# Group statistics of the last block gathered through the tensor engine and aggregated on the vector engine, with the first step's matmul units regrouped

A Trainium2 kernel in raw Bass, reviewed for correctness before it was run.

## The reference

~~~python
import numpy as np
import jax
import jax.numpy as jnp
def _softmax(x, axis=-1):
    return jax.nn.softmax(x, axis=axis)
def _gelu(x):
    return jax.nn.gelu(x, approximate=True)
def _silu(x):
    return jax.nn.silu(x)
def _sigmoid(x):
    return jax.nn.sigmoid(x)
def _layernorm(x, axis=-1, eps=1e-05):
    m = jnp.mean(x, axis=axis, keepdims=True)
    v = jnp.var(x, axis=axis, keepdims=True)
    return (x - m) / jnp.sqrt(v + eps)
def _scatter_add(tgt, idx, src, axis=0):
    return tgt.at[idx].add(src)
def _segment_sum(src, seg, n):
    return jax.ops.segment_sum(src, seg, n)
kernel_name = 'mk_conv_preact_d1_conv_nchw2048_r4_e35d4c'
def setup_inputs(seed: int=0):
    np.random.seed(seed)
    _w = jnp.asarray
    def _rec_inputs():
        import jax
        import jax.numpy as jnp
        _gk = jax.random.key(seed)
        x = -0.0004039 + 1 * jax.random.normal(jax.random.fold_in(_gk, 1), (4, 512, 32, 48), jnp.float32)
        return x
    x = _rec_inputs()
    def _L0_conv_setup():
        import jax, jax.numpy as jnp
        import numpy as np
        key = jax.random.key(seed)
        k1, k2, k3 = jax.random.split(key, 3)
        N, C, H, W = (4, 512, 32, 48)
        feature = jax.random.normal(k1, (N, C, H, W), dtype=jnp.float32)
        conv_w = jax.random.normal(k2, (C, C, 1, 9), dtype=jnp.float32) * 0.01
        conv_b = jax.random.normal(k3, (C,), dtype=jnp.float32) * 0.01
        prelu_a = jnp.asarray(0.25, dtype=jnp.float32)
        return {'feature': feature, 'conv_w': conv_w, 'conv_b': conv_b, 'prelu_a': prelu_a}
    _L0_conv_all = _L0_conv_setup()
    _L0_conv_in = {k: v for k, v in _L0_conv_all.items() if k in ('conv_w', 'conv_b', 'prelu_a')}
    del _L0_conv_all
    return {'x': x, 'L0_conv_conv_w': _L0_conv_in['conv_w'], 'L0_conv_conv_b': _L0_conv_in['conv_b'], 'L0_conv_prelu_a': _L0_conv_in['prelu_a']}
def reference(x, L0_conv_conv_w, L0_conv_conv_b, L0_conv_prelu_a):
    import jax
    import jax.numpy as jnp
    def _L0_conv_ref(feature, conv_w, conv_b, prelu_a):
        import jax, jax.numpy as jnp
        import numpy as np
        Wc = conv_w[:, :, 0, 4]
        def step(prev, x_i):
            y = jnp.einsum('oc,nch->noh', Wc, prev) + conv_b[None, :, None]
            y = jnp.where(y >= 0, y, prelu_a * y)
            cur = y + x_i
            return (cur, cur)
        x = jnp.moveaxis(feature, 3, 0)
        _, fwd_rest = jax.lax.scan(step, x[0], x[1:])
        fl = jnp.concatenate([x[0:1], fwd_rest], axis=0)
        _, bwd_rest = jax.lax.scan(step, fl[-1], fl[:-1], reverse=True)
        out = jnp.concatenate([bwd_rest, fl[-1:]], axis=0)
        return jnp.moveaxis(out, 0, 3)
    def _gn(v, G=32, eps=1e-05):
        B_, C_, H_, W_ = v.shape
        g = v.reshape(B_, G, C_ // G, H_, W_)
        m = jnp.mean(g, axis=(2, 3, 4), keepdims=True)
        s = jnp.var(g, axis=(2, 3, 4), keepdims=True)
        return ((g - m) / jnp.sqrt(s + eps)).reshape(v.shape)
    def _ln_c(v, eps=1e-06):
        m = jnp.mean(v, axis=1, keepdims=True)
        s = jnp.var(v, axis=1, keepdims=True)
        return (v - m) / jnp.sqrt(s + eps)
    def _ln_t(v, eps=1e-05):
        m = jnp.mean(v, axis=-1, keepdims=True)
        s = jnp.var(v, axis=-1, keepdims=True)
        return (v - m) / jnp.sqrt(s + eps)
    def _to_tokens(v):
        B_, C_, H_, W_ = v.shape
        return v.reshape(B_, C_, H_ * W_).transpose(0, 2, 1)
    def _from_tokens(t, like):
        B_, C_, H_, W_ = like.shape
        return t.transpose(0, 2, 1).reshape(B_, C_, H_, W_)
    x = x + _L0_conv_ref(_gn(x), L0_conv_conv_w, L0_conv_conv_b, L0_conv_prelu_a)
    return x
_drawn_inputs = setup_inputs
def setup_inputs(seed=0):
    import zlib
    import numpy as np
    out = dict(_drawn_inputs(seed))
    spreads = {}
    factors = {'L0_conv_conv_b': 8.0}
    for name, (base, spread) in spreads.items():
        noise = np.random.default_rng([zlib.crc32(name.encode()), seed]).standard_normal(out[name].shape)
        drawn = base * np.exp(spread * noise) if base else spread * noise
        out[name] = jnp.asarray(drawn.astype(out[name].dtype))
    for name, factor in factors.items():
        out[name] = (out[name] * factor).astype(out[name].dtype)
    return out
~~~

## The kernel before

This version passed the check below.

~~~python
from contextlib import ExitStack
import concourse.bass as bass
from concourse import mybir
ALU = mybir.AluOpType
ACT = mybir.ActivationFunctionType
F32 = mybir.dt.float32
P = 128
GROUP = 16
EPS = 1e-5
UNITS = [(0, 0), (0, 1), (0, 2), (0, 3), (1, 0), (1, 1), (1, 2), (2, 0), (3, 0),
         (2, 1), (3, 1), (2, 2), (3, 2), (1, 3), (2, 3), (3, 3)]
LAST_UNITS = [(0, 0), (0, 1), (0, 2), (0, 3), (1, 0), (1, 1), (2, 0), (3, 0), (2, 1), (3, 1),
              (1, 2), (2, 2), (3, 2), (1, 3), (2, 3), (3, 3)]
FIRST = [UNITS[:1], UNITS[1:]]
ORDER = [("part", 0), ("whole", 0), ("part", 1), ("part", 2), ("whole", 1), ("whole", 2), ("part", 3), ("whole", 3)]
PAIRS = {0: 1, 2: 3, 4: 5, 6: 7, 8: 9}
PIECES = {13: [16, 32], 14: [16, 16, 16], 15: [16, 16, 16]}
BY_ACT = {**{b: (0, 32) for b in range(0, 12, 2)}, 1: (0, 16), 12: (0, 16), 14: (0, 16), 15: (0, 16)}
LAST_ORDER = [(what, o) for o in range(4) for what in ("part", "whole")]
BATCHES = [(0, 0, 4), (1, 0, 4), (2, 0, 4), (3, 0, 3), (3, 3, 4)]
KEEP_UP = {(9, 0): 3, (10, 0): 3, (12, 0): 2, (13, 1): 3, (14, 1): 3, (15, 1): 1}
SPREAD = [16, 16, 16, 32, 16]
EARLY = 8
CHUNK = 4
APART = 3
OWN = 3
LATER = 10
AHEAD = 1
PER_STEP = [3, 3, 4, 3, 4, 3, 3]
def scan_program(nc, x, w, par, out):
    KT, _, N, W, H = x.shape
    COLS = N * H
    FEAT = KT * COLS
    C = KT * P
    FWD = W - 1
    STEPS = 2 * FWD
    NBLK = KT * N
    BLK = W * H
    UNIT = 16
    FULL = UNIT * H
    LAST = len(BATCHES) - 1
    assert KT == 4 and N == 4 and W == 48 and FEAT == FULL
    with ExitStack() as ctx:
        def sb(name, shape):
            return ctx.enter_context(nc.sbuf_tensor(name, shape, F32))
        def sem(name):
            return ctx.enter_context(nc.semaphore(name))
        xin = sb("xin", [P, KT, N, W, H])
        state = sb("state", [P, W, KT, COLS])
        w_t = sb("w_t", [P, KT, C])
        above = sb("above", [P, 2, KT, COLS])
        below = sb("below", [P, 2, KT, COLS])
        same_group = sb("same_group", [P, P])
        params = sb("params", [P, KT + 1])
        centre = sb("centre", [P, P])
        negative = sb("negative", [P, KT + 1])
        minus_half = sb("minus_half", [P, N])
        eps = sb("eps", [P, 1])
        bstat = sb("bstat", [P, NBLK, 10, 3])
        chan = sb("chan", [P, KT, N, 2])
        dev2 = sb("dev2", [P, KT, N])
        minus_shift = sb("minus_shift", [P, 1])
        off2 = sb("off2", [P, 1])
        zero_eps = sb("zero_eps", [P, 2])
        goff2 = sb("goff2", [P, 1])
        var_eps = sb("var_eps", [P, KT, N])
        mean = sb("mean", [P, KT, N])
        rstd = sb("rstd", [P, KT, N])
        psum = ctx.enter_context(nc.psum_tensor("psum", [P, 8, FULL], F32))
        idle = psum[:, 3, 0:P]
        def spread(t, bank, at):
            k, n0, n1 = BATCHES[t]
            size = (n1 - n0) * SPREAD[t]
            return psum[:, bank, at:at + 2 * size].rearrange("p (v n r) -> p v n r", v=2, n=n1 - n0)
        def gsums(t):
            return spread(t, 7 if t == LAST else 6, 0)
        def gmean(t):
            return gsums(t)[:, 0]
        def gvar(t):
            return gsums(t)[:, 1]
        def gdev(t):
            return spread(t, 4, P)[:, 0]
        gshift = spread(LAST, 5, 0)[:, 0]
        goffs2 = spread(LAST, 5, 0)[:, 1]
        def pieces(b):
            return PIECES.get(b, [W])
        x_loaded = [[sem(f"x_loaded{b}_{i}") for i in range(len(pieces(b)))] for b in range(NBLK)]
        w_loaded = [sem(f"w_loaded{k}") for k in range(KT)]
        for first, second in PAIRS.items():
            x_loaded[second] = x_loaded[first]
        params_loaded = sem("params_loaded")
        negated = sem("negated")
        counts_step = sem("counts_step")
        counts_set = sem("counts_set")
        group_step = sem("group_step")
        group_made = sem("group_made")
        act_step = sem("act_step")
        act_stats = sem("act_stats")
        stats_done = sem("stats_done")
        chan_done = sem("chan_done")
        dev_done = sem("dev_done")
        centre_step = sem("centre_step")
        centre_made = sem("centre_made")
        dev2_done = sem("dev2_done")
        gshift_done = sem("gshift_done")
        shift_kept = sem("shift_kept")
        gmean_done = sem("gmean_done")
        off2_done = sem("off2_done")
        goff2_done = sem("goff2_done")
        gvar_done = sem("gvar_done")
        var_done = sem("var_done")
        last_var_done = sem("last_var_done")
        mean_kept = sem("mean_kept")
        rstd_done = sem("rstd_done")
        centred = sem("centred")
        early_done = sem("early_done")
        own_centred = sem("own_centred")
        first_done = sem("first_done")
        norm_done = sem("norm_done")
        tile_done = sem("tile_done")
        above_done = sem("above_done")
        below_done = sem("below_done")
        part_done = sem("part_done")
        state_ready = sem("state_ready")
        out_ready = sem("out_ready")
        input_added = sem("input_added")
        early_stored = sem("early_stored")
        stored = sem("stored")
        SROW, XROW = W * FEAT, NBLK * BLK
        def reg(eng, value, low, high):
            return value if isinstance(value, int) else eng.snap(value, min_val=low, max_val=high)
        def ready(eng, ap):
            eng.lower_ap(ap)
            return ap
        def state_tile(eng, step, o):
            return bass.AP(state, reg(eng, step * FEAT + o * COLS, 0, SROW - COLS), [[SROW, P], [1, COLS]])
        def state_step(eng, step):
            return bass.AP(state, reg(eng, step * FEAT, 0, SROW - FEAT), [[SROW, P], [H, NBLK], [1, H]])
        def xin_step(eng, step):
            return bass.AP(xin, reg(eng, step * H, 0, BLK - H), [[XROW, P], [BLK, NBLK], [1, H]])
        def source(j, forward):
            return j if forward else j * -1 + STEPS
        def target(j, forward):
            return j + 1 if forward else j * -1 + (STEPS - 1)
        def loop(eng, first, last, body):
            n = (last - first) // 2
            if n > 1:
                with eng.Fori(0, n) as turn:
                    for u in range(2):
                        body(turn * 2 + (first + u), (first + u) % 2)
                first += 2 * n
            for j in range(first, last):
                body(j, j % 2)
        def units(b):
            found = []
            begin = 0
            mine = BY_ACT.get(b, (0, 0))
            for i, size in enumerate(pieces(b)):
                w0 = begin
                begin += size
                while w0 < begin:
                    by_act = w0 == mine[0] and mine[1] > 0
                    w1 = mine[1] if by_act else w0 + UNIT
                    assert w1 <= begin
                    found.append((w0, w1, i, by_act))
                    w0 = w1
            return found
        def record(b, i):
            return sum(1 if by_act else 2 for _, _, _, by_act in units(b)[:i])
        def x_part(b, w0, w1):
            return xin[:, b // N, b % N, w0:w1, :].rearrange("p w h -> p (w h)")
        act_blocks = sorted(BY_ACT)
        free = {step: state[:, W - step, :, :] for step in range(1, APART + 1)}
        block = ctx.enter_context(nc.Block())
        @block.sync
        def _(sp):
            for b in (b for b in range(NBLK) if b not in PAIRS.values()):
                n1 = (PAIRS[b] if b in PAIRS else b) % N + 1
                w0 = 0
                for i, size in enumerate(pieces(b)):
                    sp.dma_start(xin[:, b // N, b % N:n1, w0:w0 + size, :],
                                 x[b // N, :, b % N:n1, w0:w0 + size, :]).then_inc(x_loaded[b][i], 16)
                    w0 += size
            for k in range(KT):
                sp.dma_start(w_t[:, k, :], w[k * P:(k + 1) * P, :]).then_inc(w_loaded[k], 16)
            sp.dma_start(params[:, :], par[:, :]).then_inc(params_loaded, 16)
            for i in range(FWD):
                step = W - 1 - i
                sp.wait_ge(out_ready, i + 1)
                sp.dma_start(out[step], free[step] if step in free else state[:, step, :, :]).then_inc(
                    early_stored if i < APART else stored, 16)
            sp.wait_ge(state_ready, 4 * (STEPS - 1) + KT - 1)
            sp.dma_start(out[0, :, 0:KT - 1, :], state[:, 0, 0:KT - 1, :]).then_inc(stored, 16)
            sp.wait_ge(state_ready, 4 * STEPS)
            sp.dma_start(out[0, :, KT - 1, :], state[:, 0, KT - 1, :]).then_inc(stored, 16)
            sp.wait_ge(early_stored, 16 * APART)
            sp.wait_ge(stored, 16 * (FWD - APART + 2))
        @block.tensor
        def _(pe):
            def spread_over(t, values):
                k, n0, n1 = BATCHES[t]
                return values[:, k, n0:n1].unsqueeze(2).to_broadcast([P, n1 - n0, SPREAD[t]])
            def means_and_variances(t):
                k, n0, n1 = BATCHES[t]
                both = chan[:, k, n0:n1, :].rearrange("p n v -> p v n").unsqueeze(3)
                return both.to_broadcast([P, 2, n1 - n0, SPREAD[t]])
            def group_deviations(t):
                pe.wait_ge(chan_done, t + 1)
                nc.tensor.matmul(gdev(t), centre[:, :], spread_over(t, chan[:, :, :, 0]),
                                 start=True, stop=True).then_inc(dev_done, 1)
            def group_sums(t):
                k, n0, n1 = BATCHES[t]
                if 0 < t < LAST:
                    pe.wait_ge(var_done, t)
                return nc.tensor.matmul(gsums(t), same_group[:, :], means_and_variances(t), start=t < LAST, stop=t == LAST)
            def group_variances(t):
                pe.wait_ge(dev2_done, t + 1)
                nc.tensor.matmul(gvar(t), same_group[:, :], spread_over(t, dev2),
                                 start=False, stop=True).then_inc(gvar_done, 1)
            def last_shift():
                pe.wait_ge(act_step, len(act_blocks))
                first = bstat[:, NBLK - 1, 0, 1:2]
                nc.tensor.matmul(gshift, same_group[:, :], first.unsqueeze(2).to_broadcast([P, 1, SPREAD[LAST]]),
                                 start=True, stop=True).then_inc(gshift_done, 1)
            def last_begin():
                pe.wait_ge(counts_set, 6)
                begin = zero_eps[:, :].unsqueeze(2).unsqueeze(3).to_broadcast([P, 2, 1, SPREAD[LAST]])
                nc.tensor.matmul(gsums(LAST), same_group[:, :], begin, start=True, stop=False)
            def last_sums():
                pe.wait_ge(chan_done, LAST + 1)
                group_sums(LAST).then_inc(gmean_done, 1)
                pe.wait_ge(off2_done, 1)
                nc.tensor.matmul(goffs2, same_group[:, :], off2[:, :].unsqueeze(2).to_broadcast([P, 1, SPREAD[LAST]]),
                                 start=True, stop=True).then_inc(gvar_done, 1)
            def keep_up(b, i):
                pe.wait_ge(x_loaded[b][i], 16)
                with pe.Fori(0, KEEP_UP[b, i]):
                    for _ in range(2):
                        nc.tensor.matmul(idle, same_group[:, :], same_group[:, :], start=True, stop=True)
            def first_units(units):
                for k, o in units:
                    if o == 0:
                        pe.wait_ge(w_loaded[k], 16)
                        if k < KT - 1:
                            pe.wait_ge(early_done, k * (EARLY // CHUNK) + 1)
                        else:
                            pe.wait_ge(first_done, 1)
                    mm = nc.tensor.matmul(psum[:, o, 0:COLS], w_t[:, k, o * P:(o + 1) * P], state[:, 0, k, :],
                                          start=k == 0, stop=k == KT - 1)
                    if k == KT - 1:
                        mm.then_inc(tile_done, 1)
            pe.wait_ge(group_made, 1)
            pe.wait_ge(centre_made, 1)
            group_deviations(0)
            group_sums(0)
            group_variances(0)
            group_deviations(1)
            group_sums(1)
            keep_up(9, 0)
            group_variances(1)
            keep_up(10, 0)
            keep_up(12, 0)
            group_deviations(2)
            group_sums(2)
            group_variances(2)
            keep_up(13, 1)
            keep_up(14, 1)
            group_deviations(3)
            group_sums(3)
            last_shift()
            last_begin()
            group_variances(3)
            keep_up(15, 1)
            first_units(FIRST[0])
            last_sums()
            first_units(FIRST[1])
            def slot(forward, units=UNITS):
                def body(j, par):
                    xs = [ready(pe, state_tile(pe, source(j, forward), k)) for k in range(KT)]
                    before = [reg(pe, j * 4 + (k - 3), 1, 4 * STEPS) for k in range(KT)]
                    seen = set()
                    for k, o in units:
                        if k not in seen:
                            seen.add(k)
                            pe.wait_ge(state_ready, before[k])
                        mm = nc.tensor.matmul(psum[:, 4 * par + o, 0:COLS], w_t[:, k, o * P:(o + 1) * P],
                                              xs[k], start=k == 0, stop=k == 3)
                        if k == 3:
                            mm.then_inc(tile_done, 1)
                return body
            loop(pe, 1, FWD, slot(True))
            loop(pe, FWD, STEPS - 1, slot(False))
            slot(False, LAST_UNITS)(STEPS - 1, (STEPS - 1) % 2)
        @block.scalar
        def _(act):
            act.wait_ge(counts_set, 6)
            junk = state[:, W - 2:W, :, :].rearrange("p w k c -> p (w k c)")
            def act_unit(nth):
                b = act_blocks[nth]
                i, (w0, w1, piece, _) = next((i, u) for i, u in enumerate(units(b)) if u[3])
                return bstat[:, b, record(b, i), :], x_part(b, w0, w1), (w1 - w0) * H, x_loaded[b][piece]
            def unit_mean(nth):
                rec, part, size, loaded = act_unit(nth)
                act.wait_ge(loaded, 16)
                nc.scalar.activation(junk[:, 0:size], part, ACT.Identity, scale=1.0 / size,
                                     accum_out=rec[:, 1:2]).then_inc(act_step, 1)
            def unit_squares(nth):
                rec, part, size, _ = act_unit(nth)
                act.wait_ge(act_step, nth + 1)
                nc.scalar.activation(junk[:, 0:size], part, ACT.Square, scale=-1.0, bias=rec[:, 1:2],
                                     accum_out=rec[:, 2:3]).then_inc(act_stats, 1)
                act.wait_ge(act_stats, nth + 1)
            def unit_stats(nth):
                unit_mean(nth)
                unit_squares(nth)
            def square_deviations(t):
                k, n0, n1 = BATCHES[t]
                act.wait_ge(dev_done, t + 1)
                nc.scalar.activation(dev2[:, k, n0:n1], gdev(t)[:, :, 0], ACT.Square).then_inc(dev2_done, 1)
            def keep_mean(t):
                k, n0, n1 = BATCHES[t]
                nc.scalar.activation(mean[:, k, n0:n1], gmean(t)[:, :, 0], ACT.Identity).then_inc(mean_kept, 1)
            def group_values(t):
                k, n0, n1 = BATCHES[t]
                act.wait_ge(gvar_done, t + 1)
                nc.scalar.activation(var_eps[:, k, n0:n1], gvar(t)[:, :, 0], ACT.Identity,
                                     bias=eps[:, 0:1]).then_inc(var_done, 1)
                keep_mean(t)
            unit_stats(0)
            unit_stats(1)
            unit_stats(2)
            unit_stats(3)
            square_deviations(0)
            group_values(0)
            unit_stats(4)
            unit_stats(5)
            square_deviations(1)
            unit_mean(6)
            group_values(1)
            unit_squares(6)
            unit_stats(7)
            square_deviations(2)
            group_values(2)
            unit_stats(8)
            unit_mean(9)
            square_deviations(3)
            unit_squares(9)
            group_values(3)
            act.wait_ge(gshift_done, 1)
            nc.scalar.activation(minus_shift[:, :], gshift[:, :, 0], ACT.Identity, scale=-1.0).then_inc(shift_kept, 1)
            act.wait_ge(shift_kept, 1)
            act.wait_ge(chan_done, LAST + 1)
            nc.scalar.activation(off2[:, :], chan[:, KT - 1, N - 1:N, 0], ACT.Square,
                                 bias=minus_shift[:, :]).then_inc(off2_done, 1)
            act.wait_ge(gmean_done, 1)
            keep_mean(LAST)
            nc.scalar.activation(goff2[:, :], gmean(LAST)[:, :, 0], ACT.Square,
                                 bias=minus_shift[:, :]).then_inc(goff2_done, 1)
            act.wait_ge(params_loaded, 16)
            nc.scalar.mul(negative[:, :], params[:, :], -1.0).then_inc(negated, 1)
            act.wait_ge(negated, 1)
            def body(j, par):
                nth = [reg(act, j * 4 + (o + 1), 1, 4 * STEPS) for o in range(KT)]
                for o in range(KT):
                    act.wait_ge(tile_done, nth[o])
                    z = psum[:, 4 * par + o, 0:COLS]
                    nc.scalar.activation(above[:, par, o, :], z, ACT.Relu, bias=params[:, o:o + 1],
                                         scale=1.0).then_inc(above_done, 1)
                    nc.scalar.activation(below[:, par, o, :], z, ACT.Relu, bias=negative[:, o:o + 1],
                                         scale=-1.0).then_inc(below_done, 1)
            loop(act, 0, STEPS, body)
        @block.vector
        def _(dve):
            def unit_stats(b, i):
                w0, w1, piece, _ = units(b)[i]
                dve.wait_ge(x_loaded[b][piece], 16)
                return nc.vector.bn_stats(bstat[:, b, record(b, i):record(b, i) + 2, :].rearrange("p r v -> p (r v)"),
                                          x_part(b, w0, w1))
            def block_stats(b):
                for i, u in enumerate(units(b)):
                    if not u[3]:
                        last = unit_stats(b, i)
                last.then_inc(stats_done, 1)
            def channel_stats(b):
                dve.wait_ge(stats_done, b + 1)
                if b in act_blocks:
                    dve.wait_ge(act_stats, act_blocks.index(b) + 1)
                used = record(b, len(units(b)))
                return nc.vector.bn_aggr(chan[:, b // N, b % N, :],
                                         bstat[:, b, 0:used, :].rearrange("p r v -> p (r v)"))
            def normalise(n, k, w0, w1):
                return nc.vector.tensor_scalar(
                    state[:, w0:w1, k, n * H:(n + 1) * H], xin[:, k, n, w0:w1, :],
                    mean[:, k, n:n + 1], rstd[:, k, n:n + 1], ALU.subtract, ALU.mult)
            dve.wait_ge(counts_set, 6)
            for b in range(NBLK - 2):
                block_stats(b)
                if b % N != 0:
                    channel_stats(b - 1)
                if b % N == N - 1:
                    channel_stats(b).then_inc(chan_done, 1)
            b = NBLK - 1
            unit_stats(b - 1, 1)
            channel_stats(b - 2)
            unit_stats(b - 1, 2).then_inc(stats_done, 1)
            channel_stats(b - 1).then_inc(chan_done, 1)
            unit_stats(b, 1)
            unit_stats(b, 2).then_inc(stats_done, 1)
            channel_stats(b).then_inc(chan_done, 1)
            k, n = KT - 1, N - 1
            dve.wait_ge(gvar_done, LAST + 1)
            dve.wait_ge(goff2_done, 1)
            nc.vector.tensor_scalar(var_eps[:, k, n:N], gvar(LAST)[:, :, 0], goff2[:, :], goffs2[:, :, 0],
                                    ALU.subtract, ALU.add).then_inc(last_var_done, 1)
            def alike(values, w0, w1):
                return values[:, k, :].unsqueeze(1).unsqueeze(3).to_broadcast([P, w1 - w0, N, H])
            def own(w0, w1):
                return state[:, w0:w1, k, :].rearrange("p w (n h) -> p w n h", n=N)
            def own_subtract(w0, w1):
                nc.vector.tensor_tensor(own(w0, w1), xin[:, k, :, w0:w1, :].rearrange("p n w h -> p w n h"),
                                        alike(mean, w0, w1), ALU.subtract).then_inc(own_centred, 1)
            def own_multiply(w0, w1):
                return nc.vector.tensor_tensor(own(w0, w1), own(w0, w1), alike(rstd, w0, w1), ALU.mult)
            dve.wait_ge(mean_kept, LAST + 1)
            own_subtract(0, 1)
            own_subtract(1, OWN)
            dve.wait_ge(own_centred, 1)
            dve.wait_ge(rstd_done, LAST + 1)
            own_multiply(0, 1).then_inc(first_done, 1)
            dve.wait_ge(own_centred, 2)
            own_multiply(1, OWN)
            def slot(forward, order=ORDER):
                def body(j, par):
                    sts = [ready(dve, state_tile(dve, target(j, forward), o)) for o in range(KT)]
                    nth = [reg(dve, j * 4 + (o + 1), 1, 4 * STEPS) for o in range(KT)]
                    def part(o):
                        dve.wait_ge(above_done, nth[o])
                        nc.vector.tensor_tensor(sts[o], above[:, par, o, :], sts[o], ALU.add).then_inc(part_done, 1)
                    def whole(o):
                        dve.wait_ge(part_done, nth[o])
                        dve.wait_ge(below_done, nth[o])
                        nc.vector.scalar_tensor_tensor(sts[o], below[:, par, o, :], negative[:, KT:KT + 1], sts[o],
                                                       ALU.mult, ALU.add).then_inc(state_ready, 1)
                    for what, o in order:
                        (part if what == "part" else whole)(o)
                return body
            later = [(n, KT - 1, OWN, EARLY) for n in range(N)]
            later += [(n, KT - 2, CHUNK, EARLY) for n in range(N)]
            OWNED = len(later)
            later += [(n, k, w0, w0 + LATER) for w0 in range(EARLY, W, LATER) for k in range(KT) for n in range(N)]
            assert (W - EARLY) % LATER == 0
            done = [AHEAD]
            for j in range(len(later)):
                if done[-1] < len(later):
                    done.append(done[-1] + (PER_STEP[j] if j < len(PER_STEP) else 2))
            beside = len(done) - 1
            def normalise_more(first, last):
                for q, (n, k, w0, w1) in enumerate(later[first:last]):
                    ins = normalise(n, k, w0, w1)
                    if first + q in (N - 1, OWNED - 1) or first + q >= OWNED and (first + q + 1 - OWNED) % NBLK == 0:
                        ins.then_inc(norm_done, 1)
            normalise_more(0, AHEAD)
            dve.wait_ge(first_done, 1)
            dve.wait_ge(early_done, (KT - 2) * (EARLY // CHUNK) + 1)
            dve.wait_ge(negated, 1)
            for j in range(beside):
                if j + 1 == OWN:
                    assert done[j] >= N, "normalised too late"
                    dve.wait_ge(norm_done, 1)
                if j + 1 == CHUNK:
                    assert done[j] >= OWNED, "normalised too late"
                    dve.wait_ge(norm_done, 2)
                if j + 1 >= EARLY and (j + 1 - EARLY) % LATER == 0:
                    chunks = 1 + (j + 1 - EARLY) // LATER
                    assert done[j] >= OWNED + chunks * NBLK, "normalised too late"
                    dve.wait_ge(norm_done, 2 + chunks)
                slot(True)(j, j % 2)
                normalise_more(done[j], done[j + 1])
            dve.wait_ge(norm_done, 2 + (len(later) - OWNED) // NBLK)
            loop(dve, beside, FWD, slot(True))
            def add_input(step):
                place = ready(dve, state_step(dve, step))
                return nc.vector.tensor_tensor(place, place, ready(dve, xin_step(dve, step)), ALU.add)
            def slot_out(j, par):
                slot(False)(j, par)
                add_input(source(j, False)).then_inc(out_ready, 1)
            def add_apart(step):
                nc.vector.tensor_tensor(free[step].rearrange("p k (n h) -> p (k n) h", n=N), state_step(dve, step),
                                        xin_step(dve, step), ALU.add).then_inc(out_ready, 1)
            add_input(0).then_inc(input_added, 1)
            dve.wait_ge(input_added, 1)
            loop(dve, FWD, STEPS - APART, slot_out)
            dve.wait_ge(early_stored, 16 * APART)
            dve.wait_ge(state_ready, 4 * (STEPS - APART))
            add_apart(APART)
            for j in range(STEPS - APART, STEPS - 1):
                slot(False)(j, j % 2)
                dve.wait_ge(state_ready, 4 * (j + 1))
                add_apart(target(j, False))
            slot(False, LAST_ORDER)(STEPS - 1, (STEPS - 1) % 2)
        @block.gpsimd
        def _(pool):
            nc.gpsimd.memset(bstat[:, :, :, :], float(FULL)).then_inc(counts_step, 1)
            pool.wait_ge(counts_step, 1)
            nc.gpsimd.memset(bstat[:, 0:12:2, 0, 0:1], float(2 * FULL)).then_inc(counts_set, 2)
            nc.gpsimd.memset(minus_half[:, :], -0.5).then_inc(counts_set, 1)
            nc.gpsimd.memset(eps[:, :], EPS).then_inc(counts_set, 1)
            nc.gpsimd.memset(zero_eps[:, 0:1], 0.0).then_inc(counts_set, 1)
            nc.gpsimd.memset(zero_eps[:, 1:2], EPS).then_inc(counts_set, 1)
            groups = same_group[:, :].rearrange("p (a b) -> p a b", b=GROUP)
            nc.gpsimd.memset(same_group[:, :], 1.0 / GROUP).then_inc(group_step, 1)
            pool.wait_ge(group_step, 1)
            nc.gpsimd.affine_select(out=groups, in_=groups, compare_op=ALU.is_ge, fill=0.0, base=0,
                                    pattern=[[-GROUP, P // GROUP], [0, GROUP]],
                                    channel_multiplier=1).then_inc(group_step, 1)
            pool.wait_ge(group_step, 2)
            nc.gpsimd.affine_select(out=groups, in_=groups, compare_op=ALU.is_ge, fill=0.0, base=GROUP - 1,
                                    pattern=[[GROUP, P // GROUP], [0, GROUP]],
                                    channel_multiplier=-1).then_inc(group_made, 1)
            pool.wait_ge(group_made, 1)
            nc.gpsimd.tensor_scalar(centre[:, :], same_group[:, :], -1.0, None, ALU.mult).then_inc(centre_step, 1)
            pool.wait_ge(centre_step, 1)
            nc.gpsimd.affine_select(out=centre[:, :], in_=centre[:, :], compare_op=ALU.not_equal,
                                    fill=1.0 - 1.0 / GROUP, base=0, pattern=[[-1, P]],
                                    channel_multiplier=1).then_inc(centre_made, 1)
            pool.wait_ge(counts_set, 6)
            def scale(t):
                k, n0, n1 = BATCHES[t]
                pool.wait_ge(*((last_var_done, 1) if t == LAST else (var_done, t + 1)))
                nc.gpsimd.tensor_tensor(rstd[:, k, n0:n1], var_eps[:, k, n0:n1], minus_half[:, n0:n1],
                                        ALU.pow).then_inc(rstd_done, 1)
            def early(values, k, w0, w1):
                return values[:, k, :].unsqueeze(1).unsqueeze(3).to_broadcast([P, w1 - w0, N, H])
            def place(k, w0, w1):
                return state[:, w0:w1, k, :].rearrange("p w (n h) -> p w n h", n=N)
            def subtract(k, w0, w1):
                nc.gpsimd.tensor_tensor(place(k, w0, w1), xin[:, k, :, w0:w1, :].rearrange("p n w h -> p w n h"),
                                        early(mean, k, w0, w1), ALU.subtract).then_inc(centred, 1)
            def multiply(k, w0, w1, nth):
                pool.wait_ge(centred, nth)
                nc.gpsimd.tensor_tensor(place(k, w0, w1), place(k, w0, w1), early(rstd, k, w0, w1),
                                        ALU.mult).then_inc(early_done, 1)
            nth = 0
            for t in range(KT - 1):
                scale(t)
                pool.wait_ge(mean_kept, t + 1)
                pool.wait_ge(rstd_done, t + 1)
                for w0 in range(0, EARLY if t < KT - 2 else CHUNK, CHUNK):
                    subtract(t, w0, w0 + CHUNK)
                    nth += 1
                    multiply(t, w0, w0 + CHUNK, nth)
            scale(LAST - 1)
            scale(LAST)
def kernel(**inputs):
    import numpy as np
    import concourse.bacc as bacc
    from concourse.bass_utils import run_bass_kernel_spmd
    x = np.asarray(inputs["x"])
    N, C, H, W = x.shape
    KT = C // P
    taps = np.asarray(inputs["L0_conv_conv_w"])
    bias = np.asarray(inputs["L0_conv_conv_b"]).reshape(KT, P).T
    slope = np.broadcast_to(np.asarray(inputs["L0_conv_prelu_a"]).reshape(1, 1), (P, 1))
    arrays = {
        "in_x": x.reshape(N, KT, P, H, W).transpose(1, 2, 0, 4, 3),
        "in_w": taps[:, :, 0, taps.shape[3] // 2].T,
        "in_par": np.concatenate([bias, slope], axis=1),
    }
    arrays = {name: np.ascontiguousarray(a) for name, a in arrays.items()}
    nc = bacc.Bacc("TRN2", target_bir_lowering=False, num_devices=1, dynamic_dma_scratch_size=1024)
    aps = [nc.dram_tensor(name, a.shape, mybir.dt.from_np(a.dtype), kind="ExternalInput").ap()
           for name, a in arrays.items()]
    out = nc.dram_tensor("out_y", (W, P, KT, N * H), F32, kind="ExternalOutput").ap()
    scan_program(nc, *aps, out)
    r = run_bass_kernel_spmd(nc, [arrays], core_ids=[0])
    y = r.results[0]["out_y"].reshape(W, P, KT, N, H)
    return np.ascontiguousarray(y.transpose(3, 2, 1, 4, 0).reshape(N, C, H, W))
~~~

## The change

The last (k = 3, n = 3) block's normalisation statistics sit on the critical path, so the chain of small ScalarE and TensorE steps for shift, squares and offsets is replaced. VectorE spreads each channel's (0, mean, variance) over 16 member slots with a selection mask. One matmul against `same_group` then hands every partition the records of its 16 group members. A prior matmul has already seeded those records with count 1 and eps, so a single `bn_aggr` yields the group mean and variance plus eps directly. Another first-step unit also moves ahead of this wait, so TensorE has more to do meanwhile.

~~~diff
--- before.py
+++ after.py
@@ -10,17 +10,18 @@
 UNITS = [(0, 0), (0, 1), (0, 2), (0, 3), (1, 0), (1, 1), (1, 2), (2, 0), (3, 0),
          (2, 1), (3, 1), (2, 2), (3, 2), (1, 3), (2, 3), (3, 3)]
 LAST_UNITS = [(0, 0), (0, 1), (0, 2), (0, 3), (1, 0), (1, 1), (2, 0), (3, 0), (2, 1), (3, 1),
               (1, 2), (2, 2), (3, 2), (1, 3), (2, 3), (3, 3)]
-FIRST = [UNITS[:1], UNITS[1:]]
+FIRST = [[(0, 0), (0, 1)],
+         [(0, 2), (0, 3), (1, 0), (1, 1), (1, 2), (2, 0), (2, 1), (3, 0), (3, 1), (2, 2), (3, 2), (1, 3), (2, 3), (3, 3)]]
 ORDER = [("part", 0), ("whole", 0), ("part", 1), ("part", 2), ("whole", 1), ("whole", 2), ("part", 3), ("whole", 3)]
 PAIRS = {0: 1, 2: 3, 4: 5, 6: 7, 8: 9}
 PIECES = {13: [16, 32], 14: [16, 16, 16], 15: [16, 16, 16]}
 BY_ACT = {**{b: (0, 32) for b in range(0, 12, 2)}, 1: (0, 16), 12: (0, 16), 14: (0, 16), 15: (0, 16)}
 LAST_ORDER = [(what, o) for o in range(4) for what in ("part", "whole")]
 BATCHES = [(0, 0, 4), (1, 0, 4), (2, 0, 4), (3, 0, 3), (3, 3, 4)]
 KEEP_UP = {(9, 0): 3, (10, 0): 3, (12, 0): 2, (13, 1): 3, (14, 1): 3, (15, 1): 1}
-SPREAD = [16, 16, 16, 32, 16]
+SPREAD = [16, 16, 16, 32]
 EARLY = 8
 CHUNK = 4
 APART = 3
 OWN = 3
@@ -58,31 +59,31 @@
         eps = sb("eps", [P, 1])
         bstat = sb("bstat", [P, NBLK, 10, 3])
         chan = sb("chan", [P, KT, N, 2])
         dev2 = sb("dev2", [P, KT, N])
-        minus_shift = sb("minus_shift", [P, 1])
-        off2 = sb("off2", [P, 1])
-        zero_eps = sb("zero_eps", [P, 2])
-        goff2 = sb("goff2", [P, 1])
-        var_eps = sb("var_eps", [P, KT, N])
-        mean = sb("mean", [P, KT, N])
+        last_chan = sb("last_chan", [P, 3])
+        one_eps = sb("one_eps", [P, 3])
+        pick = sb("pick", [P, GROUP, 3])
+        picked = sb("picked", [P, GROUP, 3])
+        moments = sb("moments", [P, 2, KT, N])
+        mean = moments[:, 0]
+        var_eps = moments[:, 1]
         rstd = sb("rstd", [P, KT, N])
         psum = ctx.enter_context(nc.psum_tensor("psum", [P, 8, FULL], F32))
         idle = psum[:, 3, 0:P]
         def spread(t, bank, at):
             k, n0, n1 = BATCHES[t]
             size = (n1 - n0) * SPREAD[t]
             return psum[:, bank, at:at + 2 * size].rearrange("p (v n r) -> p v n r", v=2, n=n1 - n0)
         def gsums(t):
-            return spread(t, 7 if t == LAST else 6, 0)
+            return spread(t, 6, 0)
         def gmean(t):
             return gsums(t)[:, 0]
         def gvar(t):
             return gsums(t)[:, 1]
         def gdev(t):
             return spread(t, 4, P)[:, 0]
-        gshift = spread(LAST, 5, 0)[:, 0]
-        goffs2 = spread(LAST, 5, 0)[:, 1]
+        members = psum[:, 7, 0:3 * GROUP]
         def pieces(b):
             return PIECES.get(b, [W])
         x_loaded = [[sem(f"x_loaded{b}_{i}") for i in range(len(pieces(b)))] for b in range(NBLK)]
         w_loaded = [sem(f"w_loaded{k}") for k in range(KT)]
@@ -101,16 +102,15 @@
         dev_done = sem("dev_done")
         centre_step = sem("centre_step")
         centre_made = sem("centre_made")
         dev2_done = sem("dev2_done")
-        gshift_done = sem("gshift_done")
-        shift_kept = sem("shift_kept")
-        gmean_done = sem("gmean_done")
-        off2_done = sem("off2_done")
-        goff2_done = sem("goff2_done")
+        pick_step = sem("pick_step")
+        last_chan_done = sem("last_chan_done")
+        picked_done = sem("picked_done")
+        members_done = sem("members_done")
+        last_moments_done = sem("last_moments_done")
         gvar_done = sem("gvar_done")
         var_done = sem("var_done")
-        last_var_done = sem("last_var_done")
         mean_kept = sem("mean_kept")
         rstd_done = sem("rstd_done")
         centred = sem("centred")
         early_done = sem("early_done")
@@ -209,30 +209,23 @@
                 nc.tensor.matmul(gdev(t), centre[:, :], spread_over(t, chan[:, :, :, 0]),
                                  start=True, stop=True).then_inc(dev_done, 1)
             def group_sums(t):
                 k, n0, n1 = BATCHES[t]
-                if 0 < t < LAST:
+                if t > 0:
                     pe.wait_ge(var_done, t)
-                return nc.tensor.matmul(gsums(t), same_group[:, :], means_and_variances(t), start=t < LAST, stop=t == LAST)
+                nc.tensor.matmul(gsums(t), same_group[:, :], means_and_variances(t), start=True, stop=False)
             def group_variances(t):
                 pe.wait_ge(dev2_done, t + 1)
                 nc.tensor.matmul(gvar(t), same_group[:, :], spread_over(t, dev2),
                                  start=False, stop=True).then_inc(gvar_done, 1)
-            def last_shift():
-                pe.wait_ge(act_step, len(act_blocks))
-                first = bstat[:, NBLK - 1, 0, 1:2]
-                nc.tensor.matmul(gshift, same_group[:, :], first.unsqueeze(2).to_broadcast([P, 1, SPREAD[LAST]]),
-                                 start=True, stop=True).then_inc(gshift_done, 1)
             def last_begin():
-                pe.wait_ge(counts_set, 6)
-                begin = zero_eps[:, :].unsqueeze(2).unsqueeze(3).to_broadcast([P, 2, 1, SPREAD[LAST]])
-                nc.tensor.matmul(gsums(LAST), same_group[:, :], begin, start=True, stop=False)
-            def last_sums():
-                pe.wait_ge(chan_done, LAST + 1)
-                group_sums(LAST).then_inc(gmean_done, 1)
-                pe.wait_ge(off2_done, 1)
-                nc.tensor.matmul(goffs2, same_group[:, :], off2[:, :].unsqueeze(2).to_broadcast([P, 1, SPREAD[LAST]]),
-                                 start=True, stop=True).then_inc(gvar_done, 1)
+                pe.wait_ge(counts_set, 8)
+                begin = one_eps[:, :].unsqueeze(1).to_broadcast([P, GROUP, 3])
+                nc.tensor.matmul(members, same_group[:, :], begin, start=True, stop=False)
+            def last_members():
+                pe.wait_ge(picked_done, 1)
+                nc.tensor.matmul(members, same_group[:, :], picked[:, :, :].rearrange("p c v -> p (c v)"),
+                                 start=False, stop=True).then_inc(members_done, 1)
             def keep_up(b, i):
                 pe.wait_ge(x_loaded[b][i], 16)
                 with pe.Fori(0, KEEP_UP[b, i]):
                     for _ in range(2):
@@ -266,14 +259,13 @@
             keep_up(13, 1)
             keep_up(14, 1)
             group_deviations(3)
             group_sums(3)
-            last_shift()
             last_begin()
             group_variances(3)
             keep_up(15, 1)
             first_units(FIRST[0])
-            last_sums()
+            last_members()
             first_units(FIRST[1])
             def slot(forward, units=UNITS):
                 def body(j, par):
                     xs = [ready(pe, state_tile(pe, source(j, forward), k)) for k in range(KT)]
@@ -292,9 +284,9 @@
             loop(pe, FWD, STEPS - 1, slot(False))
             slot(False, LAST_UNITS)(STEPS - 1, (STEPS - 1) % 2)
         @block.scalar
         def _(act):
-            act.wait_ge(counts_set, 6)
+            act.wait_ge(counts_set, 8)
             junk = state[:, W - 2:W, :, :].rearrange("p w k c -> p (w k c)")
             def act_unit(nth):
                 b = act_blocks[nth]
                 i, (w0, w1, piece, _) = next((i, u) for i, u in enumerate(units(b)) if u[3])
@@ -345,18 +337,8 @@
             unit_mean(9)
             square_deviations(3)
             unit_squares(9)
             group_values(3)
-            act.wait_ge(gshift_done, 1)
-            nc.scalar.activation(minus_shift[:, :], gshift[:, :, 0], ACT.Identity, scale=-1.0).then_inc(shift_kept, 1)
-            act.wait_ge(shift_kept, 1)
-            act.wait_ge(chan_done, LAST + 1)
-            nc.scalar.activation(off2[:, :], chan[:, KT - 1, N - 1:N, 0], ACT.Square,
-                                 bias=minus_shift[:, :]).then_inc(off2_done, 1)
-            act.wait_ge(gmean_done, 1)
-            keep_mean(LAST)
-            nc.scalar.activation(goff2[:, :], gmean(LAST)[:, :, 0], ACT.Square,
-                                 bias=minus_shift[:, :]).then_inc(goff2_done, 1)
             act.wait_ge(params_loaded, 16)
             nc.scalar.mul(negative[:, :], params[:, :], -1.0).then_inc(negated, 1)
             act.wait_ge(negated, 1)
             def body(j, par):
@@ -380,20 +362,20 @@
                 for i, u in enumerate(units(b)):
                     if not u[3]:
                         last = unit_stats(b, i)
                 last.then_inc(stats_done, 1)
-            def channel_stats(b):
+            def channel_stats(b, to=None):
                 dve.wait_ge(stats_done, b + 1)
                 if b in act_blocks:
                     dve.wait_ge(act_stats, act_blocks.index(b) + 1)
                 used = record(b, len(units(b)))
-                return nc.vector.bn_aggr(chan[:, b // N, b % N, :],
+                return nc.vector.bn_aggr(chan[:, b // N, b % N, :] if to is None else to,
                                          bstat[:, b, 0:used, :].rearrange("p r v -> p (r v)"))
             def normalise(n, k, w0, w1):
                 return nc.vector.tensor_scalar(
                     state[:, w0:w1, k, n * H:(n + 1) * H], xin[:, k, n, w0:w1, :],
                     mean[:, k, n:n + 1], rstd[:, k, n:n + 1], ALU.subtract, ALU.mult)
-            dve.wait_ge(counts_set, 6)
+            dve.wait_ge(counts_set, 8)
             for b in range(NBLK - 2):
                 block_stats(b)
                 if b % N != 0:
                     channel_stats(b - 1)
@@ -405,14 +387,16 @@
             unit_stats(b - 1, 2).then_inc(stats_done, 1)
             channel_stats(b - 1).then_inc(chan_done, 1)
             unit_stats(b, 1)
             unit_stats(b, 2).then_inc(stats_done, 1)
-            channel_stats(b).then_inc(chan_done, 1)
+            channel_stats(b, last_chan[:, 1:3]).then_inc(last_chan_done, 1)
             k, n = KT - 1, N - 1
-            dve.wait_ge(gvar_done, LAST + 1)
-            dve.wait_ge(goff2_done, 1)
-            nc.vector.tensor_scalar(var_eps[:, k, n:N], gvar(LAST)[:, :, 0], goff2[:, :], goffs2[:, :, 0],
-                                    ALU.subtract, ALU.add).then_inc(last_var_done, 1)
+            dve.wait_ge(pick_step, 1 + P // GROUP)
+            dve.wait_ge(last_chan_done, 1)
+            nc.vector.tensor_tensor(picked[:, :, :], last_chan[:, :].unsqueeze(1).to_broadcast([P, GROUP, 3]),
+                                    pick[:, :, :], ALU.mult).then_inc(picked_done, 1)
+            dve.wait_ge(members_done, 1)
+            nc.vector.bn_aggr(moments[:, :, k, n], members).then_inc(last_moments_done, 1)
             def alike(values, w0, w1):
                 return values[:, k, :].unsqueeze(1).unsqueeze(3).to_broadcast([P, w1 - w0, N, H])
             def own(w0, w1):
                 return state[:, w0:w1, k, :].rearrange("p w (n h) -> p w n h", n=N)
@@ -420,9 +404,10 @@
                 nc.vector.tensor_tensor(own(w0, w1), xin[:, k, :, w0:w1, :].rearrange("p n w h -> p w n h"),
                                         alike(mean, w0, w1), ALU.subtract).then_inc(own_centred, 1)
             def own_multiply(w0, w1):
                 return nc.vector.tensor_tensor(own(w0, w1), own(w0, w1), alike(rstd, w0, w1), ALU.mult)
-            dve.wait_ge(mean_kept, LAST + 1)
+            dve.wait_ge(mean_kept, LAST)
+            dve.wait_ge(last_moments_done, 1)
             own_subtract(0, 1)
             own_subtract(1, OWN)
             dve.wait_ge(own_centred, 1)
             dve.wait_ge(rstd_done, LAST + 1)
@@ -504,10 +489,12 @@
             pool.wait_ge(counts_step, 1)
             nc.gpsimd.memset(bstat[:, 0:12:2, 0, 0:1], float(2 * FULL)).then_inc(counts_set, 2)
             nc.gpsimd.memset(minus_half[:, :], -0.5).then_inc(counts_set, 1)
             nc.gpsimd.memset(eps[:, :], EPS).then_inc(counts_set, 1)
-            nc.gpsimd.memset(zero_eps[:, 0:1], 0.0).then_inc(counts_set, 1)
-            nc.gpsimd.memset(zero_eps[:, 1:2], EPS).then_inc(counts_set, 1)
+            nc.gpsimd.memset(last_chan[:, 0:1], 0.0).then_inc(counts_set, 1)
+            nc.gpsimd.memset(one_eps[:, 0:1], 1.0).then_inc(counts_set, 1)
+            nc.gpsimd.memset(one_eps[:, 1:2], 0.0).then_inc(counts_set, 1)
+            nc.gpsimd.memset(one_eps[:, 2:3], EPS).then_inc(counts_set, 1)
             groups = same_group[:, :].rearrange("p (a b) -> p a b", b=GROUP)
             nc.gpsimd.memset(same_group[:, :], 1.0 / GROUP).then_inc(group_step, 1)
             pool.wait_ge(group_step, 1)
             nc.gpsimd.affine_select(out=groups, in_=groups, compare_op=ALU.is_ge, fill=0.0, base=0,
@@ -522,12 +509,18 @@
             pool.wait_ge(centre_step, 1)
             nc.gpsimd.affine_select(out=centre[:, :], in_=centre[:, :], compare_op=ALU.not_equal,
                                     fill=1.0 - 1.0 / GROUP, base=0, pattern=[[-1, P]],
                                     channel_multiplier=1).then_inc(centre_made, 1)
-            pool.wait_ge(counts_set, 6)
+            nc.gpsimd.memset(pick[:, :, :], 0.0).then_inc(pick_step, 1)
+            for g in range(P // GROUP):
+                pool.wait_ge(pick_step, g + 1)
+                nc.gpsimd.affine_select(out=pick[:, :, :], in_=pick[:, :, :], compare_op=ALU.not_equal,
+                                        fill=float(GROUP), base=-GROUP * g, pattern=[[-1, GROUP], [0, 3]],
+                                        channel_multiplier=1).then_inc(pick_step, 1)
+            pool.wait_ge(counts_set, 8)
             def scale(t):
                 k, n0, n1 = BATCHES[t]
-                pool.wait_ge(*((last_var_done, 1) if t == LAST else (var_done, t + 1)))
+                pool.wait_ge(*((last_moments_done, 1) if t == LAST else (var_done, t + 1)))
                 nc.gpsimd.tensor_tensor(rstd[:, k, n0:n1], var_eps[:, k, n0:n1], minus_half[:, n0:n1],
                                         ALU.pow).then_inc(rstd_done, 1)
             def early(values, k, w0, w1):
                 return values[:, k, :].unsqueeze(1).unsqueeze(3).to_broadcast([P, w1 - w0, N, H])
~~~

## The check

The check is the build for the chip, then a run in the instruction-level simulator with its race detector on. The run must end, and the outputs must be finite and agree with the reference within bounds. The ways it can end:

A. it passes
B. a data race: two accesses to the same memory (SBUF, PSUM or DRAM) that nothing orders, a PSUM bank conflict among them
C. a semaphore race: a wait that different increments can meet, or an increment or clear that is not ordered with a wait and can change what the wait sees
D. deadlock or hang: instructions wait on each other for ever, whether the build finds the cycle, the simulator stops, or the run times out
E. NaN or inf turns up in an output or on the way
F. wrong values: finite, but they differ from the reference by more than the check allows
G. a read of memory that was never written or still holds another tile's data, or an access out of bounds
H. the build refuses the kernel: no space, an operand or instruction that the hardware rules do not allow, or a check of the builder such as low-precision accumulation
I. the chip stops the program with an error

## The review, before the run

**Arithmetic of the new path.** `pick` starts at 0. Eight `affine_select` calls put 16.0 where p − c − 16g = 0, using the same `not_equal` and fill convention as `centre`. Hence `picked[p, c, v]` is 16·last_chan[p, v] only for c = p mod 16.

- Multiplying by `same_group` (1/16 within a group) gives each partition m the record of member c of its own group.
- `last_begin` contributes 16 · (1/16) · (1, 0, EPS). The records are therefore (1, mean_c, var_c + EPS).
- The ScalarE-made records show the layout is count, mean, sum of squares. With count 1, the third field is the variance itself.
- `bn_aggr` returns the group mean, and mean(var_c) + EPS + var(mean_c). Eps enters once, and `scale(LAST)` reads `var_eps[:, 3, 3:4]`.

**Semaphore counts.**
- `counts_set`: 2 + 1 + 1 + 1 + 3 = 8, and every wait is now 8.
- `pick_step`: 1 memset + 8 selects = 9, and VectorE waits `1 + P // GROUP` = 9. Pool waits g + 1 before each in-place select.
- `chan_done` now reaches 4; the largest wait is `group_deviations(3)` at 4.
- `mean_kept` reaches 4, and VectorE waits `LAST` = 4.
- `gvar_done` and `var_done` reach 4.
- `rstd_done` reaches 5, as waited.

**Ordering of new buffers.**
- `last_chan`: Pool writes column 0 under `counts_set`. VectorE writes columns 1:3 and waits `last_chan_done`.
- `picked`: `picked_done` before the matmul.
- `members`: `members_done` before `bn_aggr`.
- `moments`: `last_moments_done` before `own_subtract` and before Pool's `scale(LAST)`.

**PSUM.**
- Bank 7 holds `members` from `last_begin` to `bn_aggr`. Between its opening and closing matmuls only banks 6, 3, 0 and 1 are written, so no start flag clears its bits.
- The next writer is slot j = 1, o = 3. It waits on `state_ready`, which VectorE raises only after waiting `last_moments_done`.
- Bank 6 is reused by batches 0–3. `keep_mean(t-1)` reads it after `var_done`. The following `chan_done` still implies a later ScalarE `act_stats`, so the next `group_sums` cannot overtake that read.
- Reads of banks 4 and 6 by batch 3 precede `mean_kept` 4, hence j = 1.

**First-step units.** The two `FIRST` lists hold all 16 pairs. Each k first appears with o = 0, so its waits come first. Each o runs from k = 0 to k = 3, and `tile_done` still rises in the order o = 0, 1, 2, 3.

**Deadlock.** `last_members` needs `picked_done`, which needs Pool's early mask and VectorE statistics, and through `act_stats` 10 ScalarE's. `first_done` needs `members_done`, issued before `FIRST[1]`. There is no cycle.

**Dropped ordering.** ScalarE's scratch in `state[:, W-2:W]` is still ordered before VectorE's normalisation by `channel_stats(15)` waiting for `act_stats` 10. That wait also carries the load of `xin` piece 0.

**Unwritten memory and names.** `chan[:, 3, 3, :]` is no longer written. Batch 3 reads only n = 0..2, so nothing reads it. `SPREAD` has four entries and is indexed only by t ≤ 3. No reference to a removed tensor or semaphore remains. The extra SBUF is a few hundred bytes per partition.

**Least trusted places.**
- `bn_aggr(moments[:, :, k, n], members)` writes two elements 16 words apart (indices 15 and 31 of `moments`). ScalarE's `group_values(3)` may be writing indices 28..30 with nothing ordering the two. The elements are disjoint. The old kernel already had unordered interleaved writes to `state` by Pool (k = 2) and VectorE (k = 3), so the detector resolves strides.
- `last_begin` gives a [16, 3] moving shape to a 48-column output. The element counts agree, and the stride-0 pattern is legal elsewhere, but a strict shape check would refuse it.
- VectorE may read PSUM, per the Trainium skill's "PSUM — Partial Sum Buffer" page, and `bn_aggr` has one tensor input here.

Chances: A 84%, B 5%, C 1%, D 1%, E 1%, F 2%, G 1%, H 5%, I 0%.

Forecast: A

## The result

The version passed the check. It also gave the right result on a Trainium2 chip.

## Why

No run with a part left out is shown. The pass, the right result on the chip and the code carry this account.

**Seed and accumulate in bank 7.** `last_begin` issues `nc.tensor.matmul(members, same_group[:, :], begin, start=True, stop=False)`, and `last_members` adds with `start=False`. On TensorE, between the two, come `group_variances(3)` in bank 6, `keep_up(15, 1)` in bank 3 and `first_units(FIRST[0])` in banks 0 and 1. No start flag touches bank 7, so the seed survives. On the chip, with `start=True` on the second matmul the seed would be overwritten. Every count would then be 0, because `last_chan[:, 0:1]` is set to 0.0, and EPS would be lost (not run).

**Numbers.** `pick` holds 16.0 where c = p mod 16 and `same_group` holds 1/16, so each member's mean and variance arrives with weight 1. The seed gives 16 · 1/16 · (1, 0, EPS). The third field of a record is a sum of squared deviations, as ScalarE's `unit_squares` shows, so with count 1 it is the variance. `bn_aggr` over 16 such records returns the group mean and the group variance plus EPS. A fill of 1.0 instead of `float(GROUP)` would shrink each member's mean and variance by a factor of 16 (not run).

**Semaphore totals.**
- `counts_set` reaches 2 + 1 + 1 + 1 + 1 + 1 + 1 = 8, and the waits ask for 8.
- `pick_step` reaches 1 + 8 = 9, and VectorE waits for `1 + P // GROUP`.
- `mean_kept` reaches only 4, since `keep_mean(LAST)` is gone, and the wait became `dve.wait_ge(mean_kept, LAST)`. At the old `LAST + 1`, VectorE would stand at that line for ever (not run).

**Order on TensorE.** TensorE runs `FIRST[0]`, then `last_members()`, then `FIRST[1]`. The wait for `first_done` belongs to unit (3, 0), which is in `FIRST[1]`. On VectorE, `dve.wait_ge(members_done, 1)` stands before the multiply that increments `first_done`. So TensorE issues the matmul that raises `members_done` before it waits for `first_done`. Had (3, 0) been placed in `FIRST[0]`, TensorE would wait for `first_done` ahead of `last_members`, while VectorE waited for `members_done` ahead of `first_done`. That is a cycle (not run).

**Reuse of bank 7.** The scan next writes it at j = 1, o = 3, behind `pe.wait_ge(state_ready, before[k])`. VectorE raises `state_ready` only after `dve.wait_ge(last_moments_done, 1)`, so the PSUM read by `bn_aggr` has ended.

**Shared tensor `moments`.** `bn_aggr` writes words 15 and 31. ScalarE's `group_values(3)` writes words 28 to 30 and, through `keep_mean(3)`, words 12 to 14; Pool's `scale(LAST - 1)` reads words 28 to 30. Nothing orders either of these against `bn_aggr`, but the words are disjoint. The consumers of 15 and 31 both wait on `last_moments_done`.

**Dropped ScalarE chain.** `channel_stats(15)` still waits for `act_stats` 10. That orders ScalarE's scratch in the last two columns of `state` before VectorE's later normalisation there.

**Not settled.** The pass fits a race detector that compares exact words, but no run isolates that. The time gained is not shown. How `bn_aggr` behaves with zero counts is not shown.

## On a chip

The version also gave the right result on a Trainium2 chip, though the number of runs is not shown. The Trainium skill's page "PSUM — Partial Sum Buffer" says data and written-bits persist across kernels. In the code, the `start=True` of `last_begin` removes that dependence for bank 7.

## The review in hindsight

The forecast was right. The deciding steps were the list of banks written between `last_begin` and `last_members` ("only banks 6, 3, 0 and 1 are written"), the recount of `counts_set`, `pick_step` and `mean_kept`, and the remark that `members_done` is "issued before `FIRST[1]`". Each closes one way in which the change could have failed.

The first of the places called least trusted, the two-word write into `moments`, was judged by a sound argument: in the earlier version, which passed, Pool's k = 2 writes and VectorE's k = 3 writes to `state` already interleave with nothing ordering them. The review named only ScalarE as the unordered neighbour. Pool's read of words 28 to 30 in `scale(LAST - 1)` is another, and ScalarE's `keep_mean(3)` also writes words 12 to 14; both are harmless for the same reason. The doubt about the [16, 3] moving operand against a 48-column output was answered by the run: the build accepted it.

## What to carry to other kernels

When a change removes a chain of steps, recount every semaphore those steps incremented and compare it with each remaining wait. When a matmul group stays open across other work, list each matmul issued in between with its bank, and check that none with a start flag falls in the open one. When units are moved ahead of a new wait, look for any whose own wait depends on what comes after it. When separate tensors become views of one, work out the word indices of accesses that nothing orders.
